# A change to a kernel

A Trainium2 kernel in raw Bass. Each change is traced through the code before it is run; then its result is given, and at the end why.

## The inputs

From the reference program:

~~~python
kernel_name = 'mk_gnn_preln_d4_gnn_r16_1c521f'
~~~

The reference program's inputs, by name, type and shape:

~~~text
x: float32 [3125, 256]
src: int32 [103125]
dst: int32 [103125]
edge_attr_18: float32 [103125, 18]
edge_attr_64: float32 [103125, 64]
edge_type_8: int32 [103125]
edge_weight: float32 [103125]
L0_gnn_Wqkv: float32 [256, 512]
L0_gnn_bqkv: float32 [512]
L0_gnn_Wk_rpe: float32 [18, 128]
L0_gnn_bk_rpe: float32 [128]
L0_gnn_Wq_rpe: float32 [18, 128]
L0_gnn_bq_rpe: float32 [128]
L1_gnn_Wq: float32 [256, 256]
L1_gnn_bq: float32 [256]
L1_gnn_Wk: float32 [256, 256]
L1_gnn_bk: float32 [256]
L1_gnn_Wv: float32 [256, 256]
L1_gnn_bv: float32 [256]
L1_gnn_We: float32 [64, 32]
L1_gnn_be: float32 [32]
L1_gnn_Wo: float32 [256, 256]
L1_gnn_bo: float32 [256]
L1_gnn_ln1_g: float32 [256]
L1_gnn_ln1_b: float32 [256]
L1_gnn_ln2_g: float32 [256]
L1_gnn_ln2_b: float32 [256]
L1_gnn_W1: float32 [256, 1024]
L1_gnn_b1: float32 [1024]
L1_gnn_W2: float32 [1024, 256]
L1_gnn_b2: float32 [256]
L1_gnn_alpha: float32 [1]
L1_gnn_beta: float32 [1]
L2_gnn_weight: float32 [8, 256, 256]
L2_gnn_gamma: float32 [256]
L2_gnn_beta: float32 [256]
L3_gnn_W: float32 [256, 256]
L3_gnn_attn_l: float32 [4, 64]
L3_gnn_attn_r: float32 [4, 64]
L3_gnn_bias: float32 [256]
~~~

## The kernel

This version passes the check below. Parts that the changes do not touch are left out, as marked.

~~~python
from contextlib import ExitStack, contextmanager
import concourse.bass as bass
from concourse import mybir
F32 = mybir.dt.float32
BF16 = mybir.dt.bfloat16
I32 = mybir.dt.int32
ALU = mybir.AluOpType
ACT = mybir.ActivationFunctionType
AX_X = mybir.AxisListType.X
P = 128
N, DIM, E = 3125, 256, 103125
BN = P - 2
# ... lines 13 to 35 left out
MOST_HEADS = 16
# ... lines 37 to 43 left out
class Layer:
    def __init__(self, kind, heads, order, q_width, koff):
        self.kind, self.heads, self.order = kind, heads, order
        self.q_width, self.koff = q_width, koff
# ... lines 48 to 141 left out
def sort_all(nc, C, A, x, by_src, by_dst, projected, kv0, q0, acc0, w_attr, attr_weights):
    ps = C.psum
# ... lines 144 to 149 left out
    H = projected.shape[1]
# ... lines 151 to 155 left out
    def at(j, b):
        return lambda k, o: j * (ROUND * k) + (b * k + o)
# ... lines 158 to 176 left out
    with phase(nc, "sort") as ph:
# ... lines 178 to 209 left out
        earlier = ph.sbuf("earlier", [P, 2, P], BF16)
# ... lines 211 to 620 left out
        class FirstPass:
# ... lines 622 to 702 left out
            def scalar(cls, act, j, b, d, tail):
                last = None if opening(j, b, 1) else ((j, b - 1) if b else (j - 1, ROUND - 1))
                if d == 0 and b == 1 and not tail:
                    if j < FILLS:
                        fill_blank(act, by_dst, j, FILLS)
                    else:
                        heads, far = C.far_tables[j - FILLS]
                        lead = MOST_HEADS - heads
                        act.dma_start(far[0:FAR_ROWS].rearrange("(p c) w -> p c w", p=P),
                                      C.far_blank[:, lead:lead + DIM + 2 * heads].unsqueeze(1).to_broadcast([P, FAR_ROWS // P, DIM + 2 * heads])
# ... lines 713 to 892 left out
def make_constants(nc, ctx):
# ... lines 894 to 896 left out
    C.psum = ctx.enter_context(nc.psum_tensor("banks", [P, 8, 512], F32))
# ... lines 898 to 922 left out
def edge_layer(nc, C, L, label, tab, q, acc, w_attr=None, beside=None):
    kind, H, O, koff = L.kind, L.heads, L.order, L.koff
    MW, OW, ps = L.msg_width, L.out_width, C.psum
# ... lines 926 to 928 left out
    HG = G * H
# ... lines 930 to 938 left out
    EXP_AT = 3 * P if kind == 0 else 2 * P
# ... lines 940 to 945 left out
    def at(j, b):
        return lambda k, o: j * (UNROLL * k) + (b * k + o)
    def size(j):
        return FINAL if isinstance(j, int) and j == ROUNDS - 1 else UNROLL
    def first_steps(j, b, n):
        return isinstance(j, int) and j * UNROLL + b < n
# ... lines 952 to 955 left out
    def after(j, b, lead):
        if b + lead < size(j):
            return j, b + lead
        return None if isinstance(j, int) and j == ROUNDS - 1 else (j + 1, b + lead - UNROLL)
# ... lines 960 to 974 left out
    with phase(nc, label) as ph:
        rec = ph.sbuf("rec", [P, UNROLL, G, RW])
        reci = rec[:].bitcast(I32)
        kv = ph.sbuf("kv", [P, BUFS, G, koff + OW])
# ... lines 979 to 986 left out
        pen = ph.sbuf("pen", [HG, 3, P + 1])
        run_max = ph.sbuf("run_max", [HG, P])
        seg_max = ph.sbuf("seg_max", [HG, P])
        last_max = ph.sbuf("last_max", [HG, P])
        below = ph.sbuf("below", [HG, P])
        expo = ph.sbuf("expo", [HG, P])
# ... lines 993 to 1014 left out
        front_copied = ph.sem("front_copied")
# ... lines 1016 to 1020 left out
        score_turned = ph.sem("score_turned")
# ... lines 1022 to 1030 left out
        msg_done = ph.sem("msg_done")
# ... lines 1032 to 1036 left out
        dve_set = ph.sem("dve_set")
        keyed = ph.sem("keyed")
        scanned = ph.sem("scanned")
        parts_ready = ph.sem("parts_ready")
        keyed_links = {0: 2, 1: 3, 3: 1}[kind]
        with ph.block() as block:
            @block.sync
            def _(sp):
                records = O.rec.rearrange("(t p) w -> p t w", p=P)
                def body(j, b):
                    if b % LOAD:
                        return
                    some = min(LOAD, size(j) - b)
                    if not first_steps(j, b, UNROLL):
                        sp.wait_ge(score_done, at(j, b)(1, some) - UNROLL)
                    sp.dma_start(rec[:, b:b + some].rearrange("p s c w -> p (s c) w"),
                                 records[:, bass.ds(j * (UNROLL * G) + b * G, some * G), word0:O.width]).then_inc(rec_in[b // LOAD], 16)
                    if beside and (j, b) == (1, 0):
                        with nc.allow_non_contiguous_dma(reason="one word per tile"):
                            load_heads(sp, beside, heads_in)
                    if beside and (j, b) == (3, 0):
                        sp.wait_ge(conts_step, 2)
                        with nc.allow_non_contiguous_dma(reason="one word per tile"):
                            store_conts(sp, beside, conts_out)
                    if beside and (j, b) == (4, 0):
                        sp.wait_ge(conts_out, 16)
                        load_conts(sp, beside, conts_in)
                steps(sp, body)
                if beside:
                    sp.wait_ge(conts_in, 16)
            @block.gpsimd
            def _(pool):
                def body(j, b):
                    r = b % BUFS
                    pool.wait_ge(rec_in[b // LOAD], j * 16 + 16)
                    for c in range(G):
                        if c % 4 == 0:
                            if not first_steps(j, b, BUFS):
                                pool.wait_ge(summed, at(j, b)(PAIRS, c // 2 + 2) - BUFS * PAIRS)
                            pool.sem_inc(gathers_begun, 1)
                        pool.indirect_dma_start(kv[:, r, c, 0:koff + DIM], None, tab,
                                                bass.IndirectOffsetOnAxis(ap=reci[:, b, c, idx:idx + 1], axis=0)
                                                ).then_inc(gathered[r][c // 4], 16)
                steps(pool, body)
            @block.tensor
            def _(pe):
                if kind == 3:
                    pe.wait_ge(parts_ready, 5)
                def spread_lo(j, b, h):
                    n = at(j, b)
                    if h == 0:
                        pe.wait_ge(cols_ready, n(1, 1))
                    if kind < 3:
                        pe.wait_ge(lo_apart, n(2, h))
                    elif not first_steps(j, b, 1):
                        pe.wait_ge(lo_apart, n(2, h) - 1)
                    for c in range(4):
                        last = pe.matmul(ps[:, LO_BANKS[h], P * c:P * c + P], lo_b[:, 4 * h + c:4 * h + c + 1].to_broadcast([P, P]),
                                         C.ident_b[:], start=True, stop=True)
                    last.then_inc(lo_rows, 1)
                def front(j, b):
                    n = at(j, b)
                    spread_lo(j, b, 0)
                    if kind == 3:
                        spread_lo(j, b, 1)
                    if kind == 0:
                        pe.wait_ge(attrs_copied, n(1, 0))
                        if not first_steps(j, b, 3):
                            pe.wait_ge(below_done, n(1, 1) - 3)
                            pe.wait_ge(tail_copied, n(1, 1) - 3)
                        for u in range(2):
                            last = pe.transpose(ps[0:K, 0, P * u:P * u + P],
                                                rec[:, b, 4 * u:4 * u + 4, :].rearrange("p c w -> p (c w)"), C.ident[:])
                        last.then_inc(front_turned, 1)
                        return
                    pe.wait_ge(front_copied, n(1, 0))
                    if kind == 1 and not first_steps(j, b, 3):
                        pe.wait_ge(tail_copied, n(1, 1) - 3)
                    pe.matmul(ps[0:HG, SEG_BANK, 0:P], seg_wide[:].rearrange("p g h -> p (g h)"), C.to_next[:],
                              start=True, stop=True).then_inc(front_turned, 1)
                def turn_seg(j, b):
                    n = at(j, b)
                    pe.wait_ge(front_copied, n(1, 0))
                    if not first_steps(j, b, 4):
                        pe.wait_ge(sums_copied, n(PAIRS, 1) - 3 * PAIRS)
                    pe.matmul(ps[0:HG, 6, OW:OW + P], seg_wide[:].rearrange("p g h -> p (g h)"), C.to_next[:],
                              start=True, stop=True).then_inc(seg_turned, 1)
                def expand_half(j, b, h):
                    n = at(j, b)
                    blocks = blocks_of(pe, O, j, b, UNROLL)
                    first = HALF_BANKS[h]
                    if not first_steps(j, b, 1):
                        pe.wait_ge(edges_used, n(2, h) - 1)
                    pe.wait_ge(attrs_copied, n(1, 1))
                    for i in range(2):
                        mine = slice(K // 2 * i, K // 2 * i + K // 2)
                        pe.matmul(ps[:, first + i, :], attr_t[mine, b % 2, h, :], w_attr[mine].rearrange("k c w -> k (c w)"),
                                  start=True, stop=False, skip_group_check=True)
                    pe.wait_ge(hot_t_ready, n(2, h + 1))
                    for i in range(2):
                        rows = q[:, bass.ds(blocks[2 * h + i], 1), :].rearrange("p o w -> p (o w)")
                        for c in range(2):
                            last = pe.matmul(ps[:, first + i, 2 * QW * c + QW:2 * QW * c + 2 * QW], hot_t[:, b % 2, 4 * h + 2 * i + c, :], rows,
                                             start=False, stop=(c == 1), skip_group_check=True)
                    last.then_inc(at_edges, 1)
                def expand(j, b, pairs):
                    n = at(j, b)
                    blocks = blocks_of(pe, O, j, b, UNROLL)
                    if kind == 3:
                        pe.wait_ge(hot_t_ready, n(2, 2))
                        pe.wait_ge(edges_used, n(1, 0))
                        for c in range(G):
                            last = pe.matmul(ps[:, 1, 3 * H * c:3 * H * c + 3 * H], hot_t[:, b % 2, c, :],
                                             q_parts[:, bass.ds(blocks[c // 2], 1)].rearrange("p o i h -> p (o i h)"), start=True, stop=True)
                        last.then_inc(at_edges, 1)
                        return
                    for m in pairs:
                        bank = BANKS[(PAIRS * b + m) % 3]
                        out = ps[:, bank, :].rearrange("p (c w) -> p c w", c=2)
                        rows = q[:, bass.ds(blocks[m], 1), :].rearrange("p o w -> p (o w)")
                        if not (isinstance(j, int) and j == 0 and PAIRS * b + m < 3):
                            pe.wait_ge(edges_used, n(PAIRS, m) - 2)
                        pe.wait_ge(hot_t_ready, n(2, m // 2 + 1))
                        for c in range(2):
                            last = pe.matmul(out[:, c, :], hot_t[:, b % 2, 2 * m + c, :], rows, start=True, stop=True,
                                             skip_group_check=True)
                        last.then_inc(at_edges, 1)
                def turn_scores(j, b):
                    n = at(j, b)
                    pe.wait_ge(score_done, n(1, 1))
                    ahead = after(j, b, 2)
                    if ahead and kind == 0:
                        pe.wait_ge(attrs_copied, at(*ahead)(1, 1))
                    if not first_steps(j, b, 1):
                        pe.wait_ge(below_done, n(1, 0))
                        if kind == 0:
                            pe.wait_ge(tail_copied, n(1, 0))
                    pe.sem_inc(turns_begun, 1)
                    bank, c0 = SCORE_AT
                    pe.transpose(ps[0:HG, bank, c0:c0 + P], score[:].rearrange("p g h -> p (g h)"), C.ident[:]).then_inc(score_turned, 1)
                def turn_back(j, b):
                    n = at(j, b)
                    pe.wait_ge(exp_done, n(1, 1))
                    pe.wait_ge(max_kept, n(1, 1))
                    ahead = after(j, b, 2)
                    if ahead and kind == 1:
                        pe.wait_ge(front_copied, at(*ahead)(1, 1))
                    if not first_steps(j, b, 1):
                        pe.wait_ge(tail_copied, n(1, 0))
                    if kind == 0 and not first_steps(j, b, 1):
                        pe.wait_ge(sums_copied, n(PAIRS, 2) - PAIRS)
                    pe.sem_inc(turns_begun, 1)
                    pe.transpose(ps[:, 0, EXP_AT:EXP_AT + HG], expo[:], C.ident[0:HG, 0:HG])
                    bank, c0 = (7, OW) if kind == 0 else (0, EXP_AT + HG)
                    pe.transpose(ps[:, bank, c0:c0 + HG], last_max[:], C.ident[0:HG, 0:HG]).then_inc(exp_turned, 1)
                def sums(j, b, h):
                    n = at(j, b)
                    if h == 0:
                        pe.wait_ge(hot_ready, n(1, 1))
                    pe.wait_ge(msg_done, n(2, h + 1))
                    newer, newest = after(j, b, 1), after(j, b, 3)
                    for m in (2 * h, 2 * h + 1):
                        if kind == 0 and m == 2 and newest:
                            pe.wait_ge(front_copied, n(1, 1) + 3)
                        if kind == 0 and m == 3 and newer:
                            pe.wait_ge(tail_copied, n(1, 1) + 1)
                        if not (first_steps(j, b, 1) and m < 2):
                            pe.wait_ge(sums_copied, n(PAIRS, m) - 1)
                        for c in (2 * m, 2 * m + 1):
                            last = pe.matmul(ps[:, 6 + m % 2, 0:OW], hot[:, b % 2, c, :], kv[:, b % BUFS, c, koff:koff + OW],
                                             start=(c % 2 == 0), stop=(kind != 1 and c % 2 == 1))
                        if kind != 1:
                            last.then_inc(summed, 1)
                def with_past(j, b, m):
                    n = at(j, b)
                    block = blocks_of(pe, O, j, b, UNROLL)[m]
                    if not (first_steps(j, b, 1) and m == 0):
                        pe.wait_ge(acc_kept, n(PAIRS, m))
                    pe.matmul(ps[:, 6 + m % 2, 0:OW], C.ident[0:BN, :],
                              acc[0:BN, bass.ds(block, 1), :].rearrange("p o w -> p (o w)"), start=False, stop=True).then_inc(summed, 1)
                front(0, 0)
                if kind == 0:
                    turn_seg(0, 0)
                if kind < 3:
                    spread_lo(0, 0, 1)
                front(0, 1)
                if kind == 0:
                    expand_half(0, 0, 0)
                else:
                    expand(0, 0, range(2))
                def body(j, b):
                    inside = b < size(j)
                    older, oldest = lagging(j, b, 1), lagging(j, b, 2)
                    ahead, beyond = (after(j, b, 1), after(j, b, 2)) if inside else (None, None)
                    if inside:
                        expand(j, b, (2,))
                    if older:
                        turn_scores(*older)
                    if oldest:
                        sums(*oldest, 0)
                        if kind == 1:
                            with_past(*oldest, 0)
                    if inside:
                        expand(j, b, (3,))
                    if oldest and kind == 1:
# ... lines 1242 to 1251 stand in the diff
                            with_past(*oldest, 2)
                    if ahead:
                        expand(*ahead, (1,))
                    if beyond:
                        front(*beyond)
                    if oldest and kind == 1:
                        with_past(*oldest, 3)
                def body_by_halves(j, b):
                    inside = b < size(j)
                    older, oldest = lagging(j, b, 1), lagging(j, b, 2)
                    ahead, beyond = (after(j, b, 1), after(j, b, 2)) if inside else (None, None)
                    if inside:
                        expand_half(j, b, 1)
                    if older:
                        turn_scores(*older)
                    if oldest:
# ... lines 1268 to 1278 stand in the diff
                        front(*beyond)
                def body_by_heads(j, b):
                    inside = b < size(j)
                    older, oldest = lagging(j, b, 1), lagging(j, b, 2)
                    ahead, beyond = (after(j, b, 1), after(j, b, 2)) if inside else (None, None)
                    if older:
                        turn_scores(*older)
                    if oldest:
                        sums(*oldest, 0)
                    if ahead:
                        expand(*ahead, None)
                    if beyond:
                        front(*beyond)
                    if older:
                        if oldest:
                            pe.wait_ge(msg_done, at(*oldest)(2, 2))
                        turn_back(*older)
                    if oldest:
                        sums(*oldest, 1)
                if kind == 0:
                    body = body_by_halves
                if kind == 3:
                    body = body_by_heads
                steps(pe, body)
                drained(body)
            @block.scalar
            def _(act):
                ends_rows = C.ends[0:T, 0:OW].rearrange("(i q) w -> q i w", q=2)
                def columns(j, b):
                    act.wait_ge(rec_in[b // LOAD], j * 16 + 16)
                    act.copy(lo_b[:], rec[:, b, :, lo])
                    act.copy(seg_wide[:], rec[:, b, :, seg:seg + 1].to_broadcast([P, G, H])).then_inc(cols_ready, 1)
                def part(j, b, h):
                    act.wait_ge(lo_rows, at(j, b)(2, h + 1))
                    act.activation(apart[:, 4 * h:4 * h + 4, :], ps[:, LO_BANKS[h], :].rearrange("p (c e) -> p c e", c=4), ACT.Abs,
                                   bias=C.minus_p[:]).then_inc(lo_apart, 1)
                def hot_rows(j, b, h):
                    n = at(j, b)
                    if not first_steps(j, b, 2):
                        act.wait_ge(at_edges, n(DU, 0) - DU)
                    act.wait_ge(lo_apart, n(2, h + 1))
                    act.activation(hot_t[:, b % 2, 4 * h:4 * h + 4, :], apart[:, 4 * h:4 * h + 4, :], ACT.Relu, bias=1.0, scale=-1.0
                                   ).then_inc(hot_t_ready, 1)
                def front(j, b):
                    n = at(j, b)
                    act.wait_ge(front_turned, n(1, 1))
                    if kind == 0:
                        if not first_steps(j, b, 2):
                            act.wait_ge(at_edges, n(DU, 0) - DU)
                        act.copy(attr_t[:, b % 2], ps[0:K, 0, 0:2 * P].rearrange("k (h e) -> k h e", h=2)).then_inc(attrs_copied, 1)
                        return
                    if not first_steps(j, b, 3):
                        act.wait_ge(max_kept, n(1, 0) - 2)
                    act.mul(pen[:, b % 3, 1:P], ps[0:HG, SEG_BANK, 1:P], BIG).then_inc(front_copied, 1)
                def penalties(j, b):
                    n = at(j, b)
                    act.wait_ge(seg_turned, n(1, 1))
                    if not first_steps(j, b, 3):
                        act.wait_ge(max_kept, n(1, 0) - 2)
                    act.mul(pen[:, b % 3, 1:P], ps[0:HG, 6, OW + 1:OW + P], BIG).then_inc(front_copied, 1)
                def one_hot(j, b, between=None):
                    n = at(j, b)
                    act.wait_ge(placed, n(2, 2))
                    for c in range(G):
                        last = act.activation(off[:, c, :], C.columns[:, c % 2, :], ACT.Abs, bias=column[:, b % 2, c:c + 1], scale=-1.0)
                    last.then_inc(off_ready, 1)
                    if between:
                        move_sums(*between, (2,))
                    if not first_steps(j, b, 2):
                        act.wait_ge(summed, n(PAIRS, 0) - PAIRS)
                    act.wait_ge(off_ready, n(1, 1))
                    act.activation(hot[:, b % 2], off[:], ACT.Relu, bias=1.0, scale=-1.0).then_inc(hot_ready, 1)
                def exponentials(j, b):
                    act.wait_ge(below_done, at(j, b)(1, 1))
                    act.activation(expo[:], below[:], ACT.Exp).then_inc(exp_done, 1)
                def tails(j, b):
                    act.wait_ge(exp_turned, at(j, b)(1, 1))
                    if kind == 0:
                        r = b % BUFS
                        act.copy(kv[:, r, :, koff + DIM:koff + MW], ps[:, 0, EXP_AT:EXP_AT + HG].rearrange("p (c h) -> p c h", c=G))
                        act.copy(kv[:, r, :, koff + MW:koff + OW], ps[:, 7, OW:OW + HG].rearrange("p (c h) -> p c h", c=G)
                                 ).then_inc(tail_copied, 1)
                        return
                    act.copy(kv[:, b % BUFS, :, koff + DIM:koff + OW].rearrange("p c (i h) -> p i c h", i=2),
                             ps[:, 0, 2 * P:2 * P + 2 * HG].rearrange("p (i c h) -> p i c h", i=2, c=G)).then_inc(tail_copied, 1)
                def move_sums(j, b, pairs):
                    n = at(j, b)
                    if 0 in pairs and b % HELD == 0:
                        act.wait_ge(ends_out, j * (UNROLL // HELD * 16) + b // HELD * 16)
                    blocks = blocks_of(act, O, j, b, UNROLL) if kind == 1 else None
                    for m in pairs:
                        act.wait_ge(summed, n(PAIRS, m + 1))
                        if kind == 1:
                            act.copy(acc[:, bass.ds(blocks[m], 1), :].rearrange("p o w -> p (o w)"), ps[:, 6 + m % 2, 0:OW]
                                     ).then_inc(acc_kept, 1)
                            act.copy(pair_sums[ENDS:P, b % HELD, m, :], ps[ENDS:P, 6 + m % 2, 0:OW]).then_inc(sums_copied, 1)
                            continue
                        if not first_steps(j, b, 1):
                            act.wait_ge(added, n(PAIRS, m) - (PAIRS - 1))
                        act.copy(pair_sums[:, b % HELD, m, :], ps[:, 6 + m % 2, 0:OW]).then_inc(sums_copied, 1)
                    if PAIRS - 1 in pairs and (b % HELD == HELD - 1 or b == size(j) - 1):
                        held = b % HELD + 1
                        act.wait_ge(sums_copied, n(PAIRS, PAIRS))
                        act.dma_start(ends_rows[:, bass.ds(at(j, b + 1 - held)(PAIRS, 0), held * PAIRS), :],
                                      pair_sums[BN:P, 0:held].rearrange("p s m w -> p (s m) w")).then_inc(ends_out, 16)
                act.wait_ge(dve_set, 1)
                columns(0, 0)
                for h in range(2):
                    part(0, 0, h)
                front(0, 0)
                if kind == 0:
                    penalties(0, 0)
                for h in range(2):
                    hot_rows(0, 0, h)
                columns(0, 1)
                def body(j, b):
                    inside = b < size(j)
                    older, oldest = lagging(j, b, 1), lagging(j, b, 2)
                    ahead, beyond = (after(j, b, 1), after(j, b, 2)) if inside else (None, None)
                    if ahead:
                        part(*ahead, 0)
                        if kind == 3:
                            part(*ahead, 1)
                        front(*ahead)
                        hot_rows(*ahead, 0)
                        if kind == 3:
                            hot_rows(*ahead, 1)
                    if older:
                        exponentials(*older)
                    if oldest:
                        move_sums(*oldest, (0, 1))
                    if ahead and kind < 3:
                        part(*ahead, 1)
                        if kind == 0:
                            penalties(*ahead)
# ... lines 1414 to 1426 stand in the diff
                steps(act, body)
                drained(body)
                act.wait_ge(ends_out, -(-STEPS // HELD) * 16)
            @block.vector
            def _(dve):
                dve.memset(pen[:], -BIG).then_inc(dve_set, 1)
                if kind > 0:
                    dve.memset(acc[:], 0.0).then_inc(dve_set, 1)
                dve.wait_ge(dve_set, 2 if kind > 0 else 1)
                if kind == 3:
                    made = [0]
                    def split(ins):
                        made[0] += 1
                        ins.then_inc(parts_ready, 1)
                        dve.wait_ge(parts_ready, made[0])
                    split(dve.tensor_copy(q_parts[:, :, 0, :], q[:]))
                    split(dve.tensor_tensor(q_left[:], q[:], q_parts[:, :, 0, :], ALU.subtract))
                    split(dve.tensor_copy(q_parts[:, :, 1, :], q_left[:]))
                    split(dve.tensor_tensor(q_left[:], q_left[:], q_parts[:, :, 1, :], ALU.subtract))
                    split(dve.tensor_copy(q_parts[:, :, 2, :], q_left[:]))
                def tie(j, b):
                    n = at(j, b)
                    dve.tensor_tensor(tied[:], rec[:, b, :, seg], O.cont_all[:, bass.ds(n(G, 0), G)], ALU.is_equal).then_inc(placed, 1)
                def place(j, b):
                    n = at(j, b)
                    if not first_steps(j, b, 2):
                        dve.wait_ge(off_ready, n(1, 0) - 1)
                    dve.wait_ge(placed, n(2, 1))
                    dve.scalar_tensor_tensor(out=column[:, b % 2, :], in0=tied[:], scalar=float(BN), in1=rec[:, b, :, lo],
                                             op0=ALU.mult, op1=ALU.max).then_inc(placed, 1)
                def scan(j, b, beside):
                    n = at(j, b)
                    behind = pen[:, b % 3]
                    dve.wait_ge(score_turned, n(1, 1))
                    dve.wait_ge(front_copied, n(1, 1))
                    bank, c0 = SCORE_AT
                    sc_t = ps[0:HG, bank, c0:c0 + P]
                    dve.tensor_tensor_scan(run_max[:], behind[:, 0:P], sc_t, -BIG, ALU.add, ALU.max).then_inc(scanned, 1)
                    if beside:
                        tie(*beside)
                    dve.wait_ge(scanned, n(2, 1))
                    dve.tensor_tensor_scan(seg_max[:, ::-1], behind[:, 1:P + 1][:, ::-1], run_max[:, ::-1], -BIG,
                                           ALU.add, ALU.max).then_inc(scanned, 1)
                    if beside:
                        place(*beside)
                    dve.wait_ge(scanned, n(2, 2))
                    dve.wait_ge(exp_turned, n(1, 0))
                    dve.tensor_tensor(below[:], sc_t, seg_max[:], ALU.subtract).then_inc(below_done, 1)
                    dve.scalar_tensor_tensor(out=last_max[:], in0=behind[:, 1:P + 1], scalar=0.0, in1=seg_max[:],
                                             op0=ALU.is_lt, op1=ALU.mult).then_inc(max_kept, 1)
                def add_sums(j, b, blocks, m):
                    n = at(j, b)
                    dve.wait_ge(sums_copied, n(PAIRS, m + 1))
                    if not (first_steps(j, b, 1) and m == 0):
                        dve.wait_ge(added, n(PAIRS, m))
                    rows = acc[:, bass.ds(blocks[m], 1), :].rearrange("p o w -> p (o w)")
                    dve.tensor_tensor(rows, pair_sums[:, b % HELD, m, :], rows, ALU.add).then_inc(added, 1)
# ... lines 1484 to 1494 stand in the diff
                def half_of(h):
                    first = HALF_BANKS[h]
                    return ps[:, first:first + 2, :].rearrange("p k (c w) -> p (k c) w", c=2)
                def key_half(j, b, h):
                    n, r = at(j, b), b % BUFS
                    if kind == 3 and h == 0:
                        dve.wait_ge(at_edges, n(1, 1))
                        dve.tensor_reduce(right[:], ps[:, 1, 0:3 * HG].rearrange("p (g i h) -> p g h i", g=G, i=3), AX_X, ALU.add
                                          ).then_inc(edges_used, 1)
                    dve.wait_ge(gathered[r][h], turn_of(j, b) * 64 + 64)
                    if kind == 0:
                        k4 = kv[:, r, 4 * h:4 * h + 4, 0:QW]
                        dve.wait_ge(at_edges, n(2, h + 1))
                        dve.tensor_tensor(k4, half_of(h)[:, :, 0:QW], k4, ALU.add).then_inc(keyed, 1)
                    if kind == 1:
                        t = slice(4 * h, 4 * h + 4)
                        k4 = kv[:, r, t, 0:QW].rearrange("p c (h d) -> p c h d", h=H)
                        ep = rec[:, b, t, 0:dh].unsqueeze(2).to_broadcast([P, 4, H, dh])
                        dve.tensor_tensor(k4, k4, ep, ALU.add).then_inc(keyed, 1)
                def multiply_half(j, b, h):
                    n, r = at(j, b), b % BUFS
                    dve.wait_ge(keyed, n(keyed_links, h + 1))
                    if kind == 0:
                        k4 = kv[:, r, 4 * h:4 * h + 4, 0:QW]
                        dve.tensor_tensor(k4, half_of(h)[:, :, QW:2 * QW], k4, ALU.mult).then_inc(edges_used, 1)
                        return
                    for m in (2 * h, 2 * h + 1):
                        k2 = kv[:, r, 2 * m:2 * m + 2, 0:QW]
                        dve.wait_ge(at_edges, n(PAIRS, m + 1))
                        dve.tensor_tensor(k2, bank_of(b, m), k2, ALU.mult).then_inc(edges_used, 1)
                def finish_scores(j, b, between):
                    n, r = at(j, b), b % BUFS
                    if kind == 3:
                        dve.wait_ge(edges_used, n(1, 1))
                        dve.tensor_tensor(score_raw[:], kv[:, r, :, 0:H], right[:], ALU.add).then_inc(keyed, 1)
                        if between:
                            between()
                        dve.wait_ge(keyed, n(1, 1))
                        dve.wait_ge(score_turned, n(1, 0))
                        dve.scalar_tensor_tensor(out=score[:], in0=score_raw[:], scalar=0.2, in1=score_raw[:],
                                                 op0=ALU.mult, op1=ALU.max).then_inc(score_done, 1)
                        return
                    dve.wait_ge(edges_used, n(DU, DU))
                    products = kv[:, r, :, 0:QW].rearrange("p g (h d) -> p g h d", h=H)
                    if kind == 0:
                        dve.wait_ge(score_turned, n(1, 0))
                        dve.tensor_reduce(score[:], products, AX_X, ALU.add).then_inc(score_done, 1)
                        if between:
                            between()
                        return
                    dve.tensor_reduce(score_raw[:], products, AX_X, ALU.add).then_inc(keyed, 1)
                    if between:
                        between()
                    dve.wait_ge(keyed, n(keyed_links, 3))
                    dve.wait_ge(score_turned, n(1, 0))
                    wt = rec[:, b, :, O.words["weight"]:O.words["weight"] + 1].to_broadcast([P, G, H])
                    dve.tensor_tensor(score[:], score_raw[:], wt, ALU.mult).then_inc(score_done, 1)
                def body(j, b):
                    inside = b < size(j)
                    older, oldest, gone = (lagging(j, b, lag) for lag in (1, 2, 3))
                    if kind == 1:
                        gone = None
                    here = (j, b) if inside else None
                    last_add = (lambda: add_sums(*gone, blocks, 3)) if gone else None
                    if beside and (j, b) == (2, 0):
                        dve.wait_ge(heads_in, 16 * 5)
                        make_conts(dve, beside, conts_step)
                    if inside:
                        key_half(j, b, 0)
                    blocks = blocks_of(dve, O, *gone, UNROLL) if gone else None
                    if gone and kind > 0:
                        add_sums(*gone, blocks, 0)
                    if inside and kind < 3:
                        multiply_half(j, b, 0)
                    if oldest:
                        weigh(*oldest, 0)
                    if gone:
                        add_sums(*gone, blocks, 1 if kind > 0 else 0)
                    if older:
                        scan(*older, here)
# ... lines 1575 to 1585 left out
                    if oldest:
                        weigh(*oldest, 1)
# ... lines 1588 to 1595 left out
def relation_sums(nc, C, O, label, tab, acc):
# ... lines 1597 to 1599 left out
    ps = C.psum
    BUFS = BUFS2
# ... lines 1602 to 1607 left out
    def at(j, b):
        return lambda k, o: j * (UNROLL * k) + (b * k + o)
# ... lines 1610 to 1711 left out
class Parts:
    def __init__(self, ph, L, far_dram):
        H, OW = L.heads, L.out_width
# ... lines 1715 to 1746 left out
    def split_tiles(self, L, sbuf):
        H = L.heads
# ... lines 1749 to 1776 left out
        pool.indirect_dma_start(S.far_dram, bass.IndirectOffsetOnAxis(ap=S.row_i[:, k:k + 1], axis=0), S.sums[:, k, :], None
                                ).then_inc(S.far_out, 16)
# ... lines 1779 to 1802 left out
def maxima(dve, L, S, home, part):
    H, MW = L.heads, L.msg_width
    blocks = blocks_in(part)
    own, far, most = home[:, blocks, MW:MW + H], S.far[:, blocks, MW:MW + H], S.most[:, blocks]
# ... lines 1807 to 1811 left out
def scales(dve, L, S, home, has_edges, part):
    H, MW = L.heads, L.msg_width
    blocks = blocks_in(part)
    own, far, most = home[:, blocks, DIM:MW], S.far[:, blocks, DIM:MW], S.most[:, blocks]
# ... lines 1816 to 1834 left out
def group_join(dve, L, S, home, g, done, extra=0):
# ... lines 1836 to 1858 left out
def split_parts(nc, C, L, ph, S, beside=Alone):
    H, O, MW, OW, ps = L.heads, L.order, L.msg_width, L.out_width, C.psum
    dh = DIM // H
    with ph.block() as block:
# ... lines 1863 to 1879 left out
        def _(pe):
            pe.wait_ge(S.conts_in, 32)
            for k in range(TB):
                last = pe.transpose(ps[0:H, k // 4, P * (k % 4):P * (k % 4) + P], S.conts[:, k, MW:MW + H], C.ident[:])
# ... lines 1884 to 1899 left out
        def _(dve):
# ... lines 1901 to 1920 left out
            dve.tensor_tensor(S.below[:], S.conts[:, :, MW:MW + H], turned, ALU.subtract).then_inc(S.conts_scaled, 1)
            dve.tensor_copy(S.sums[:, :, MW:MW + H], turned)
            dve.wait_ge(S.factor_done, 1)
            dve.tensor_tensor(S.conts[:, :, DIM:MW], S.conts[:, :, DIM:MW], S.factor[:], ALU.mult).then_inc(S.conts_ready, 1)
# ... lines 1925 to 1965 left out
    ps, O = C.psum, L.order
# ... lines 1967 to 1970 left out
        S = Parts(ph, L, far_dram)
# ... lines 1972 to 2181 left out
    ps, O = C.psum, L.order
# ... lines 2183 to 2192 left out
        S = Parts(ph, L, far_dram)
# ... lines 2194 to 2515 left out
def batch_norm_and_tables(nc, C, label, agg, x, right, feat, gamma_dram, beta_dram, w_dram, att_l_dram, att_r_dram):
    ps = C.psum
    H = att_l_dram.shape[0]
# ... lines 2519 to 2725 left out
        S = Parts(ph, L, far_dram)
# ... lines 2727 to 2774 left out
        C.orders = (by_src, by_dst)
# ... lines 2776 to 2835 left out
~~~

## The check

Each version is built for the chip and then run in the instruction-level simulator with its race detector on. The run must end, and the outputs must be finite and agree with the reference within bounds. A version can fail by a data race, a semaphore race, a deadlock, NaN or inf, wrong values, a read of memory that it has not written, or a refusal by the build. The simulator fills memory that was never written with NaN and refuses most reads of bytes that still belong to an earlier tile.

## Change 1, to the kernel above

~~~diff
--- before.py
+++ after.py
@@ -1242,10 +1242,12 @@
                         with_past(*oldest, 1)
                     if ahead:
                         spread_lo(*ahead, 1)
-                    if older:
-                        turn_back(*older)
                     if ahead:
                         expand(*ahead, (0,))
+                    if older:
+                        if oldest:
+                            pe.wait_ge(msg_done, at(*oldest)(2, 2))
+                        turn_back(*older)
                     if oldest:
                         sums(*oldest, 1)
                         if kind == 1:
@@ -1268,11 +1270,12 @@
                         sums(*oldest, 0)
                     if ahead:
                         spread_lo(*ahead, 1)
-                    if older:
-                        turn_back(*older)
-                    if ahead:
                         turn_seg(*ahead)
                         expand_half(*ahead, 0)
+                    if older:
+                        if oldest:
+                            pe.wait_ge(msg_done, at(*oldest)(2, 2))
+                        turn_back(*older)
                     if oldest:
                         sums(*oldest, 1)
                     if beyond:
@@ -1414,13 +1417,11 @@
                         hot_rows(*ahead, 1)
                     if beyond:
                         columns(*beyond)
-                    if older and kind < 3:
-                        tails(*older)
                     if older:
                         one_hot(*older, oldest if kind == 1 else None)
                     elif oldest and kind == 1:
                         move_sums(*oldest, (2,))
-                    if older and kind == 3:
+                    if older:
                         tails(*older)
                     if oldest:
                         move_sums(*oldest, (3,) if kind == 1 else (2, 3))
@@ -1484,11 +1485,15 @@
                 def weigh(j, b, h):
                     if h == 0:
                         dve.wait_ge(tail_copied, at(j, b)(1, 1))
+                        if kind == 0 and after(j, b, 1):
+                            dve.wait_ge(score_turned, at(j, b)(1, 2))
+                        if kind == 1:
+                            left = [lead for lead in (3, 2, 1) if after(j, b, lead)]
+                            if left:
+                                dve.wait_ge(front_copied, at(j, b)(1, 1 + left[0]))
                     t, r = slice(4 * h, 4 * h + 4), b % BUFS
                     v4 = kv[:, r, t, koff:koff + DIM].rearrange("p c (h d) -> p c h d", h=H)
-                    exps = kv[:, r, t, koff + DIM:koff + MW]
-                    if kind == 3:
-                        exps = ps[:, 0, 2 * P:2 * P + HG].rearrange("p (c h) -> p c h", h=H)[:, t]
+                    exps = ps[:, 0, EXP_AT:EXP_AT + HG].rearrange("p (c h) -> p c h", h=H)[:, t]
                     dve.tensor_tensor(v4, v4, bc(exps, dh), ALU.mult).then_inc(msg_done, 1)
                 def bank_of(b, m):
                     return ps[:, BANKS[(PAIRS * b + m) % 3], :].rearrange("p (c w) -> p c w", c=2)
~~~

### Trace

1. Hunks in diff order.
- PE `body` (kind 1): `expand(*ahead,(0,))` moves ahead of `turn_back(*older)`, and `turn_back` gains `pe.wait_ge(msg_done, at(*oldest)(2, 2))`. It touches bank 0, BANKS, `at_edges` and `exp_turned`.
- PE `body_by_halves` (kind 0): `turn_seg` and `expand_half(*ahead, 0)` move ahead of `turn_back`, which gains the same wait.
- ACT body: `tails(*older)` moves after `one_hot` for kinds 0 and 1. It touches `tail_copied`, the kv tail, and banks 0 and 7.
- DVE `weigh`: new waits on `score_turned` (kind 0) and `front_copied` (kind 1). `exps` is now read from bank 0 at `EXP_AT` for every kind, no longer from the kv tail.

2. Kind 3 first. `EXP_AT = 3 * P if kind == 0 else 2 * P` gives 2P, the address kind 3 already read. `body_by_heads` already had its wait, and kind 3's `tails` already followed `one_hot`. Kind 3 is therefore unchanged.

3. New operand. `turn_back` writes `ps[:, 0, EXP_AT:EXP_AT + HG]` from `expo[:]`, whose rows are (g h). `tails` reads the same columns as `(c h)` for kind 0, and the `(i c h)` view with i=0 agrees for kind 1. `[:, t]` picks the right four tiles, so values match the kv tail. PSUM is one input of the `tensor_tensor` and `v4` is SBUF; the Trainium skill's PSUM page allows VectorE at most one PSUM tensor input. The bytes are written before the read: `tail_copied` t+1 implies `exp_turned` t+1.

4. Kind 0: which PE writes to bank 0 can meet weigh(t)? The PE page states that matmuls complete in program order. PE body s runs: expand_half(s,1), turn_scores(s-1), sums(s-2,0), spread_lo, turn_seg(s+1), expand_half(s+1,0), turn_back(s-1), sums(s-2,1), front(s+2). The definition of `SCORE_AT` is left out; `turn_scores` waiting on `attrs_copied` and `tail_copied` for kind 0 fits bank 0. After turn_back(t), with t=s-1, come front(t+3), then in the next body turn_scores(t+1), then turn_back(t+1). weigh(t) waits `score_turned` at t+2, which is turn_scores(t+1) complete, so front(t+3) is behind it. turn_back(t+1) waits `msg_done` 2t+2, both halves. With t=5: weigh waits 7, and turn_back(6) waits 12. The PE side is bracketed.

5. Kind 0: ACT reads of bank 0 against weigh(t)? The PSUM page says two readers of one bank and quadrant also collide. tails(t) is finished by the kept `tail_copied` wait. The attr copy of front(t+3) is finished because turn_scores(t+1) waits `attrs_copied` for `after(t+1, 2)` = t+3. front(t+4) is written only after turn_back(t+1). At the end, weigh(last) has no `after`, so it skips the wait, but no front or turn_scores remains. The first trip, weigh(0) in DVE body 2, waits `score_turned` 2 from PE body 2 and is closed likewise.

6. Kind 1: bank 0 writers. For this kind `front` waits `tail_copied` and `turn_back` waits `front_copied`, which fits SEG_BANK 0. Could `SCORE_AT` also be in bank 0? Its line is left out. `turn_scores` for kind 1 waits neither `tail_copied` nor `front_copied`, as a bank-0 target would need. `spread_lo` serializes every part through `lo_apart` n(2,h), which fits a single LO bank. One LO bank, three BANKS, 6, 7 and 0 make seven, leaving one for the scores. Printed lines point to a separate bank.

7. Kind 1 ordering. After turn_back(t) in body t+1 comes front(t+3). weigh(t) waits `front_copied` at t+1+3 = t+4, meaning front(t+3) was written and copied by ACT, so neither PE nor ACT is in bank 0. The next write, turn_back(t+1), waits `msg_done` 2t+2. front(t+4) lies behind that on PE. Near the end `left[0]` falls to 2 and then 1, naming the last step's front in both cases, the final one. weigh(last) waits nothing and no front is left. Closed.

8. Could the new `front_copied` wait deadlock? DVE body s, weigh(s-2,0), needs ACT front(s+1). That is near the start of ACT body s, and its PE front(s+1) is near the end of PE body s-1. PE body s-1 needs weigh(s-3), which is in DVE body s-1. ACT front(s+1) also needs `max_kept` s-1, from scan(s-2) in DVE body s-1. Everything points backwards. A very short FINAL round could make `after(..., 3)` name a missing step; FINAL is left out, but kind 0's `newest` wait already uses that same lead.

9. Could the kind 0 wait deadlock? turn_scores(s-1) needs `score_done` s and tails(s-2) from the bodies s-1, and ACT front(s+1) early in body s. It precedes everything in PE body s that waits on weigh(s-2). No cycle.

10. turn_back(s-1) now waits weigh(s-2,1), after DVE scan(s-1). scan waits turn_scores(s-1) and `exp_turned` s-1, which is turn_back(s-2). The left-out DVE lines 1575-1585 may hold the second key and multiply halves; those need at_edges of step s, given by expand(s,(3,)) or expand_half(s,1), both earlier in PE body s. Nothing printed on that path needs turn_back(s-1).

11. Moved expands. Kind 1: expand(s+1,(0,)) waits `edges_used` 4s+2, given by multiply_half(s,0) early in DVE body s, and hot_rows(s+1,0), early in ACT. Kind 0: expand_half waits `edges_used` 2s+1, the same multiply. turn_seg(s+1) waits `sums_copied` 4(s-2)+1, from ACT move_sums(s-2), behind exponentials(s-1), which needs `below_done` s but not turn_back(s-1). The `added` count for m=0 is 4(s-3)+1, from add_sums(s-3,0), placed in DVE before scan. No cycle.

12. Delayed tails. Kind 0: sums(s-2,1), m=3, waits tails(s-1), now after one_hot(s-1); that needs `summed` 4(s-2) and `placed` 2s, both from step s-1's bodies. Kind 1: one_hot's `between` needs with_past(s-2,2), which precedes front(s+2), the first PE wait on tails(s-1). move_sums for pair 3 comes after tails, as with_past(s-2,3) comes after front. The two sides interleave without a cycle.

13. kv tail: sums(t) still follows `msg_done`, which follows weigh's `tail_copied` wait, so the late copy lands first. The gather writes only `0:koff + DIM`. Each new wait uses a counter that rises from one engine by ones, with absolute thresholds.

14. Weighing. No fault found. The riskiest access is the DVE read of bank 0 in `weigh`, closed below by the `score_turned` and `front_copied` waits and above by `pe.wait_ge(msg_done, at(*oldest)(2, 2))`. The residue is the unseen `SCORE_AT` for kind 1 and FINAL. The forecast is a pass.

Verdict before the run: it passes the check (chance of passing: 87 in 100).

### Result

The version failed with a data race.

~~~text
PsumBankConflict: PSUM bank conflict (core 0): Activation READ(banks) and the earlier PE WRITE(banks) both use PSUM bank 6, partitions 0-31, and nothing orders them: the earlier instruction is PE instruction #9091 and engine Activation is only synchronized with PE instructions through #9084.
Prior Instruction I-41021 :  PE Matmult wait:S[edges0_front_copied]>=3 out=[dt.float32@banks_set+3360:[[4096, 128], [1, 128]]] in=[dt.float32@to_next_set:[[128, 128], [1, 128]], dt.float32@edges0_seg_wide_set:[[128, 128], [1, 128]]] start_tensor_calc=True stop_tensor_calc=True tile_size=(128, 128) tile_position=(0, 0)  update:S[edges0_seg_turned]++1
Current Instruction I-52584 : ACT TensorCopy wait:S[edges0_summed]>=1 out=[dt.float32@edges0_pair_sums_set:[[4608, 128], [1, 288]]] in=[dt.float32@banks_set+3072:[[4096, 128], [1, 288]]]  update:S[edges0_sums_copied]++1
~~~

## Trying a fix

The PE write is `turn_seg` of step 3: `front_copied` 3, bank 6 from `OW`. The ACT read is `move_sums` of step 0, pair 0, waiting `summed` 1; ACT knows PE only through #9084, and the write is #9091. Both fall in trip 2. `turn_seg` skips `n(PAIRS, 1) - 3 * PAIRS` under `first_steps(j, b, 4)`, so step 3 skips its threshold 12 + 1 - 12 = 1. Formerly `turn_back` of step 1 stood before it and waited `sums_copied` 4 + 2 - 4 = 2; the hunk in `body_by_halves` put it behind. A repair can hold `turn_seg` until that copy is done. Shrinking the exemption to 3 steps supplies this and keeps the new order. Steps 0 to 2 need none: no sum precedes them. The kind 1 body has no `turn_seg`.

~~~diff
--- before.py
+++ after.py
@@ -1118,5 +1118,5 @@
                     n = at(j, b)
                     pe.wait_ge(front_copied, n(1, 0))
-                    if not first_steps(j, b, 4):
+                    if not first_steps(j, b, 3):
                         pe.wait_ge(sums_copied, n(PAIRS, 1) - 3 * PAIRS)
                     pe.matmul(ps[0:HG, 6, OW:OW + P], seg_wide[:].rearrange("p g h -> p (g h)"), C.to_next[:],
~~~

Step 3 now waits for `sums_copied` 1, the copy named in the message; later steps already had the matching wait. The copy needs `below_done` 2, whose scan needs the earlier `turn_scores` and only `turn_back` of step 0, so no cycle appears. Pair 1 lies in bank 7, still guarded by `turn_back`. The remaining risk is a second conflict hidden behind this one, in bank 0 or in the left-out lines. Chance of passing: 87 in 100.

The patched version passed the check.

The run confirms that one guard was the fault: `turn_seg` of step 3 now waits for the copy in its bank, and no hidden second fault shows; the patched version was not run on a chip. This cures it. It gives up only trip 2's freedom to issue `turn_seg` and the following `expand_half` before that copy. Moving `turn_seg` back behind `turn_back` would also mend it, but would undo part of the change.

## Why change 1 failed

The rule is that of a PSUM bank conflict. The Trainium skill's PSUM page says that TensorE and ScalarE in one bank and quadrant collide even at disjoint columns, raising an error and mostly giving the reader wrong data. On hardware the copy can therefore read wrong data if the two overlap (not run).

The trace in hindsight. Step 11 went wrong. It wrote "turn_seg(s+1) waits `sums_copied` 4(s-2)+1" and used that only to look for a cycle. The formula is right, but the guard `first_steps(j, b, 4)` removes the wait at s=2. The first trips were never run for this moved call.

No step asked who reads bank 6 when `turn_seg` writes it. Steps 4 to 7 followed bank 0 alone, although step 1 had noted that `turn_seg` moves ahead of `turn_back`.

Listing the waits that `turn_seg` lost by moving would have shown it, since `turn_back` carries one on `sums_copied` that already holds in that trip. Step 14's "No fault found" fell with this.

To carry over. When a PSUM access moves ahead of a block on the same engine, list the waits in that block that it used to inherit, and check its own guarded wait on the first trip where the bank is already in use.
